# A change to a kernel

A Trainium2 kernel in raw Bass. Each change is traced through the code before it is run; then its result is given, and at the end why.

## The inputs

From the reference program:

~~~python
kernel_name = 'mk_vit_tower_d1_tok_img1024_r4_512eac'
~~~

The reference program's inputs, by name, type and shape:

~~~text
x: float32 [64, 3, 96, 96]
L0_tok_W: float32 [256, 768]
L0_tok_b: float32 [256]
L0_tok_cls_token: float32 [1, 1, 256]
L0_tok_pos_enc: float32 [1, 37, 256]
L0_attn_wq: float32 [256, 256]
L0_attn_wk: float32 [256, 256]
L0_attn_wv: float32 [256, 256]
L0_attn_wo: float32 [256, 256]
L0_attn_w1: float32 [256, 704]
L0_attn_w2: float32 [704, 256]
L0_attn_w3: float32 [256, 704]
L0_attn_ln1_g: float32 [256]
L0_attn_ln1_b: float32 [256]
L0_attn_ln2_g: float32 [256]
L0_attn_ln2_b: float32 [256]
L0_ffn_gate_wi: float32 [256, 1024]
L0_ffn_gate_bi: float32 [1024]
L0_ffn_gate_wo: float32 [1024, 256]
L0_ffn_gate_bo: float32 [256]
L0_ffn_exp_wi: float32 [8, 256, 1024]
L0_ffn_exp_bi: float32 [8, 1024]
L0_ffn_exp_wo: float32 [8, 1024, 256]
L0_ffn_exp_bo: float32 [8, 256]
~~~

## The kernel

This version passes the check below. Parts that the changes do not touch are left out, as marked.

~~~python
from contextlib import ExitStack
import concourse.bass as bass
from concourse import mybir
import numpy as np
F32 = mybir.dt.float32
BF16 = mybir.dt.bfloat16
U32 = mybir.dt.uint32
ALU = mybir.AluOpType
ACT = mybir.ActivationFunctionType
AX = mybir.AxisListType
P = 128
IMAGES, CH, SIDE, PATCH = 64, 3, 96, 16
GRID = SIDE // PATCH
SEQ = GRID * GRID + 1
D = 256
DM = D // P
HEADS, HD = 16, 16
HIDDEN = 704
GLU = [min(P, HIDDEN - P * i) for i in range((HIDDEN + P - 1) // P)]
EXPERTS, FF = 8, 1024
FT = FF // P
PK = CH * PATCH * PATCH // P
GROUPS = 4
GI = IMAGES // GROUPS
GT = GI * SEQ
HALF = GT // 2
TILES = [(a, min(P, GT - a)) for a in range(0, GT, P)]
NT = len(TILES)
BATCHES = (range(0, 3), range(3, NT))
PAIRS = GI // 2
PITCH = 64
TOKENS = IMAGES * SEQ
SLOTS = 64
EBUFS = 4
CHUNKS = TOKENS // SLOTS
ROW = D + EXPERTS
LAMBDA, ALPHA = 1.0507009873554805, 1.6732632423543772
LA = LAMBDA * ALPHA
EPS = 1e-5
NEG = -1.0e30
STORES = 2
PRIMED = 16
C_ID, C_TRI, C_MASK = 0, P, 2 * P
C_COS = C_MASK + 8 * SEQ
C_SIN = C_COS + NT * HD
C_IOTA = C_SIN + NT * HD
C_TOK = C_IOTA + NT * EXPERTS
C_HEAD = C_TOK + NT
C_PAR = C_HEAD + 4
C_PAD = C_PAR + 2
C_LNLA = C_PAD + SLOTS
C_ALL = C_LNLA + 1
def constants():
# ... lines 54 to 57 left out
    key = np.tile(np.arange(SEQ), 8)
# ... lines 59 to 75 left out
DENSE = [0, 1, 2, 3]
SCORE = [4, 6]
PATCH_STEPS = range(0, CH)
EMBED_STEPS = (4, 7)
# ... lines 80 to 94 left out
def each_tile(kind):
    return [(kind, t) for t in range(NT)]
def back_jobs(front):
    def halves(turned, kinds, per):
        return [j for n in range(2) for j in [(turned, t) for t in BATCHES[n]] + [(k, n * per + f) for f in range(per) for k in kinds]]
    return (
        list(attention_steps(front)) + each_tile("wo") + [("embed", i) for i in range(len(EMBED_STEPS), 2 * DM)] * front
        + halves("a2", ("glu", "up"), len(GLU)) + each_tile("w2") + each_tile("token") * front + halves("y", ("gate",), FT) + each_tile("logit")
        + (each_tile("a1") + each_tile("qk") + [("v", i) for i in range(PAIRS // 2)]) * front + [("pos", 0)] + each_tile("qkT") * front
    )
FIRST_JOBS = (
    [("patch", i) for i in range(2 * PK)] + [("embed", i) for i in range(2 * DM)] + each_tile("token") + each_tile("a1") + each_tile("qk")
    + [("v", i) for i in range(PAIRS // 2)] + each_tile("qkT")
)
def expert_steps():
    yield from (("xT", 0), ("xT", 1), ("mid", 0))
    for e in range(EXPERTS):
        if e + 2 < EXPERTS:
            yield ("xT", e + 2)
        if e + 1 < EXPERTS:
            yield ("mid", e + 1)
        yield ("down", e)
        if e:
            yield ("back", e - 1)
    yield ("back", EXPERTS - 1)
SETUP_JOBS = [("wt", i) for i in range(PK)] + [("small", 0), ("posT", 0)]
class Banks:
    def __init__(self):
        self.uses = [0] * 8
        self.jobs = {}
        self.turn = 0
        self.scores = 0
        self.section("setup", SETUP_JOBS, 1)
        self.section("first", FIRST_JOBS, 1)
        self.section("loop", back_jobs(True), GROUPS - 1)
        self.section("last", back_jobs(False), 1)
        self.section("count", [("all", 0)], 1)
        self.section("expert", list(expert_steps()), 0)
# ... lines 133 to 146 left out
        for job, (bank, before) in placed.items():
            self.jobs[(name,) + job] = (bank, base[bank] + before, count[bank])
        self.uses = [u + times * c for u, c in zip(base, count)]
    def bank(self, name, *job):
        return self.jobs[(name,) + job][0]
    def vacant(self, name, *job, g=0):
        bank, before, per = self.jobs[(name,) + job]
        return g * per + before
    def filled(self, name, *job, g=0):
        return self.vacant(name, *job, g=g) + 1
    emptied = filled
def build(nc, x, tok_W, tok_b, cls_token, pos_enc, wq, wk, wv, wo, w1, w2, w3, ln1_g, ln1_b, ln2_g, ln2_b,
# ... lines 159 to 161 left out
    with ctx:
        def sb(name, shape, dt=F32):
            return ctx.enter_context(nc.sbuf_tensor(name, shape, dt))
        def sem(name):
            return ctx.enter_context(nc.semaphore(name))
        rows = nc.dram_tensor("token_rows", [TOKENS + SLOTS, ROW], F32, kind="Internal").ap()
        lists = nc.dram_tensor("expert_lists", [EXPERTS * TOKENS, 1], U32, kind="Internal").ap()
        con = sb("con", [P, C_ALL])
        ident = con[:, C_ID:C_ID + P]
# ... lines 171 to 173 left out
        ones = sb("ones", [P, P])
        small_rows = sb("small_rows", [P, P])
        small = sb("small", [P, P])
        WT = sb("WT", [P, PK, D])
# ... lines 178 to 185 left out
        gwi_s = gate_area[:, 0:DM * FF].rearrange("p (k n) -> p k n", k=DM)
        gwo_s = gate_area[:, DM * FF:].rearrange("p (f n) -> p f n", f=FT)
        gbo_s = sb("gbo_s", [P, D])
        S_TB, S_CLS, S_G1, S_B1, S_G2, S_B2 = 0, 2, 4, 6, 8, 10
        S_GB = 12
        S_EB = S_GB + FT
        S_EO = S_EB + EXPERTS * FT
        S_ROWS = S_EO + EXPERTS * DM
        gate_exp_bias = sb("gate_exp_bias", [P, FT])
        gate_lin_bias = sb("gate_lin_bias", [P, FT])
        XC = PATCH * SIDE
        EW = DM * FF
        VN, KN = PAIRS * D, 2 * DM * 4 * 2 * SEQ
        arena = sb("arena", [P, 2 * XC + VN + KN])
        xin = arena[:, 0:2 * XC].rearrange("p (c n) -> p c n", c=2)
        V = arena[:, 2 * XC:2 * XC + VN].rearrange("p (i n) -> p i n", i=PAIRS)
# ... lines 202 to 225 left out
        probsT = sb("probsT", [P, 2, 2, 4 * P])
# ... lines 227 to 232 left out
        th = sb("th", [P, 4, HALF])
# ... lines 234 to 256 left out
        ewi = [a[:, 0:EW].rearrange("p (k n) -> p k n", k=DM) for a in expert_areas]
        ewo = [a[:, EW:2 * EW].rearrange("p (f n) -> p f n", f=FT) for a in expert_areas]
        most = sb("most", [P, 1])
        flag_u = sb("flag_u", [P, 1], U32)
        slot_tok = sb("slot_tok", [SLOTS, EXPERTS], U32)
        pad_row = sb("pad_row", [P, SLOTS], U32)
        zero_rows = sb("zero_rows", [SLOTS, ROW])
        xg = probs[:].rearrange("p a h n -> p (a h n)")[0:SLOTS, 0:EXPERTS * ROW].rearrange("p (b n) -> p b n", b=EXPERTS)
        turned = swapped[:].rearrange("p a n -> p (a n)")
        xT, dT = (turned[:, i * 2 * DM * SLOTS:(i + 1) * 2 * DM * SLOTS].rearrange("p (b m n) -> p b m n", b=2, m=DM) for i in range(2))
        ye = turned[0:SLOTS, 4 * DM * SLOTS:4 * DM * SLOTS + 2 * D].rearrange("p (b n) -> p b n", b=2)
        pre, ee, el = (qk[:, i, :].rearrange("p (f n) -> p f n", f=FT) for i in range(3))
        ehT = qk[:, 3:5, :].rearrange("p b (f n) -> p b f n", f=FT)
        ps = ctx.enter_context(nc.psum_tensor("ps", [P, 8, 512], F32))
        full = [sem(f"bank_filled{b}") for b in range(8)]
        free = [sem(f"bank_emptied{b}") for b in range(8)]
        waits_passed = sem("waits_passed")
# ... lines 274 to 276 left out
        small_in = sem("small_in")
# ... lines 278 to 303 left out
        row_out = sem("row_stored")
        list_out = sem("list_stored")
        flag_ready = sem("flag_ready")
        slots_in = sem("slots_in")
        gathered = [sem(f"rows_gathered{e}") for e in range(EXPERTS)]
        ew_in = [sem(f"expert_weights_in{b}") for b in range(EBUFS)]
        pre_ready = sem("expert_pre_ready")
        act_ready = sem("expert_act_ready")
        added = [sem(f"expert_rows_added{e}") for e in range(EXPERTS)]
        def bank(*job):
            return ps[:, banks.bank(*job), :]
        def turns_of(job, g):
            return g if job[0] in ("loop", "expert") else 0
        def full_of(eng, *job, g=0):
            eng.wait_ge(full[banks.bank(*job)], banks.filled(*job, g=turns_of(job, g)))
        def read_of(eng, *job, g=0):
            eng.wait_ge(free[banks.bank(*job)], banks.emptied(*job, g=turns_of(job, g)))
        def all_read(eng, S, kind, indices, g=0):
            last = {banks.bank(S, kind, i): i for i in indices}
            alone(eng)
            for i in last.values():
                read_of(eng, S, kind, i, g=g)
        def vacant_for(eng, *job, g=0):
            eng.wait_ge(free[banks.bank(*job)], banks.vacant(*job, g=turns_of(job, g)))
        def alone(eng):
            eng.sem_inc(waits_passed, 1)
        def filled(ins, *job):
            ins.then_inc(full[banks.bank(*job)], 1)
        def emptied(ins, *job):
            ins.then_inc(free[banks.bank(*job)], 1)
        def expert_passes(eng, body):
            body(0)
            eng.wait_ge(flag_ready, 1)
            more = eng.value_load(flag_u[0:1, 0:1], min_val=0, max_val=1)
            with eng.If(more > 0):
                with eng.Fori(1, CHUNKS) as c:
                    body(c)
        E = "expert"
        LAST = GROUPS - 1
        x_rows = x.rearrange("b c (n r) w -> c b n (r w)", r=PATCH)
        block = ctx.enter_context(nc.Block())
        def store(eng, dst, src, g, done):
            whole = NT - 1
            a, n = TILES[whole]
            eng.dma_start(dst[bass.ds(g * GT, whole * P), :].rearrange("(t p) d -> p t d", p=P), src[:, 0:whole, :]).then_inc(done, 16)
            eng.dma_start(dst[bass.ds(g * GT + a, n), :], src[0:n, whole, :]).then_inc(done, 16)
        @block.sync
        def _(sp):
# ... lines 352 to 357 left out
            pos_nat = h0[0:SEQ, 0, :]
            sp.dma_start(pos_nat, pos_enc[0]).then_inc(small_in, 16)
            for at, v in ((S_TB, tok_b), (S_G1, ln1_g), (S_B1, ln1_b), (S_G2, ln2_g), (S_B2, ln2_b), (S_GB, gate_bi)):
                n = v.shape[0] // P
                sp.dma_start(small_rows[at:at + n, :], v.rearrange("(n p) -> n p", p=P)).then_inc(small_in, 16)
            sp.dma_start(small_rows[S_CLS:S_CLS + DM, :], cls_token[0, 0, :].rearrange("(n p) -> n p", p=P)).then_inc(small_in, 16)
            sp.dma_start(small_rows[S_EB:S_EB + EXPERTS * FT, :], exp_bi.rearrange("e (n p) -> (e n) p", p=P)).then_inc(small_in, 16)
            sp.dma_start(small_rows[S_EO:S_EO + EXPERTS * DM, :], exp_bo.rearrange("e (n p) -> (e n) p", p=P)).then_inc(small_in, 16)
            sp.dma_start(wqk_s[:, :, 0:D], wq.rearrange("(k p) n -> p k n", p=P)).then_inc(weight_in, 16)
            sp.dma_start(wqk_s[:, :, D:2 * D], wk.rearrange("(k p) n -> p k n", p=P)).then_inc(weight_in, 16)
            sp.dma_start(wv_s[:], wv.rearrange("(k p) n -> p k n", p=P)).then_inc(weight_in, 16)
            sp.dma_start(wo_s[:], wo.rearrange("(k p) n -> p k n", p=P)).then_inc(weight_in, 16)
            sp.dma_start(w1_s, w1.rearrange("(k p) n -> p k n", p=P)).then_inc(weight_in, 16)
            sp.dma_start(w3_s, w3.rearrange("(k p) n -> p k n", p=P)).then_inc(weight_in, 16)
# ... lines 372 to 375 left out
            sp.dma_start(gwo_s, gate_wo.rearrange("(k p) n -> p k n", p=P)).then_inc(weight_in, 16)
            sp.dma_start(gbo_s[:], gate_bo.rearrange("(a n) -> a n", a=1).to_broadcast([P, D])).then_inc(weight_in, 16)
            sp.wait_ge(const_ready, 3)
            sp.dma_start(rows[TOKENS:TOKENS + SLOTS, :], zero_rows[:]).then_inc(row_out, 16)
            def load_patches(g, more):
                sp.wait_ge(xp_ready, g * CH + 1)
                alone(sp)
                sp.dma_start(xin[0:GI * GRID, 0, :], x_rows[2, bass.ds(g * GI, GI)]).then_inc(x_in[2], 16)
                if more:
                    sp.wait_ge(xp_ready, g * CH + 2)
                    alone(sp)
                    sp.dma_start(xin[0:GI * GRID, 1, :], x_rows[1, bass.ds((g + 1) * GI, GI)]).then_inc(x_in[1], 16)
                    sp.wait_ge(xp_ready, g * CH + 3)
                    alone(sp)
                    sp.dma_start(xin[0:GI * GRID, 0, :], x_rows[0, bass.ds((g + 1) * GI, GI)]).then_inc(x_in[0], 16)
            def store_group(g):
                for t in range(NT):
                    read_of(sp, "loop", "w2", t, g=g)
                    alone(sp)
                store(sp, out, H2, g, h2_out)
                sp.wait_ge(weights_ready, g + 1)
                alone(sp)
                store(sp, rows, y, g, row_out)
# ... lines 399 to 402 left out
            load_patches(LAST, False)
            store_group(LAST - 1)
            def load_expert(e):
                sp.dma_start(ewi[e % EBUFS], exp_wi[e].rearrange("(k p) n -> p k n", p=P)).then_inc(ew_in[e % EBUFS], 16)
                sp.dma_start(ewo[e % EBUFS], exp_wo[e].rearrange("(f p) n -> p f n", p=P)).then_inc(ew_in[e % EBUFS], 16)
            full_of(sp, "last", "out", 2 * PAIRS - 1)
            load_expert(0)
            full_of(sp, "last", "w2", NT - 1)
            load_expert(1)
            full_of(sp, "last", "logit", NT - 1)
            load_expert(2)
            load_expert(3)
            sp.wait_ge(list_out, PRIMED + 16 * 2 * NT * (GROUPS + 1))
            def body(c):
                if not isinstance(c, int):
                    for e in range(EBUFS):
                        full_of(sp, E, "down", e + EBUFS, g=c - 1)
                        alone(sp)
                        load_expert(e)
                    for e in range(EXPERTS):
                        sp.wait_ge(added[e], PRIMED + 16 * c)
                        alone(sp)
                sp.dma_start(slot_tok[:], lists.rearrange("(e t) o -> t e o", e=EXPERTS)[bass.ds(c * SLOTS, SLOTS), :, 0],
                             allow_slow_non_contiguous=True).then_inc(slots_in, 16)
                for e in range(EBUFS, EXPERTS):
                    full_of(sp, E, "down", e - EBUFS, g=c)
                    alone(sp)
                    load_expert(e)
# ... lines 431 to 434 left out
        def _(pe):
            def turn_tiles(S, job, src, g, f, tiles=range(NT)):
                for t in tiles:
                    a, n = TILES[t]
                    vacant_for(pe, S, job, t, g=g)
                    ready = {"a1": z1_ready, "a2": z2_ready, "y": y_ready}[job]
                    pe.wait_ge(ready, f * NT + t + 1)
                    for m in range(DM):
                        mm = pe.transpose(bank(S, job, t)[:, m * P:m * P + n], src[0:n, t, m * P:(m + 1) * P], ident[0:n, 0:n])
                    filled(mm, S, job, t)
            pe.wait_ge(con_in, 16)
            pe.wait_ge(tokw_in, 16)
            wnat = patT.rearrange("p k n -> p (k n)")[:, 0:DM * PK * P].rearrange("p (m f) -> p m f", m=DM)
            for k in range(PK):
                vacant_for(pe, "setup", "wt", k)
                for m in range(DM):
                    mm = pe.transpose(bank("setup", "wt", k)[:, m * P:(m + 1) * P], wnat[:, m, k * P:(k + 1) * P], ident)
                filled(mm, "setup", "wt", k)
            pe.wait_ge(small_in, 16 * 10)
            vacant_for(pe, "setup", "small", 0)
            filled(pe.transpose(bank("setup", "small", 0)[:, 0:S_ROWS], small_rows[0:S_ROWS, :], ident[0:S_ROWS, 0:S_ROWS]), "setup", "small", 0)
            vacant_for(pe, "setup", "posT", 0)
            for m in range(DM):
                mm = pe.transpose(bank("setup", "posT", 0)[:, m * SEQ:(m + 1) * SEQ], h0[0:SEQ, 0, m * P:(m + 1) * P], ident[0:SEQ, 0:SEQ])
            filled(mm, "setup", "posT", 0)
            pe.wait_ge(setup_done, 2)
            def patch(S, g, f, i):
                k, side = i // 2, i % 2
                c, upper = k // 2, k % 2
                if i % 4 == 0:
                    pe.wait_ge(xp_ready, f * CH + c + 1)
                vacant_for(pe, S, "patch", i, g=g)
                for j in range(3):
                    mm = pe.transpose(bank(S, "patch", i)[:, j * GI * GRID:(j + 1) * GI * GRID], xp[0:GI * GRID, upper, 3 * side + j, :],
                                      ident[0:GI * GRID, 0:GI * GRID])
                filled(mm, S, "patch", i)
            def embed(S, g, i):
                n, m = i // DM, i % DM
                vacant_for(pe, S, "embed", i, g=g)
                if i == 0:
                    all_read(pe, S, "patch", range(2 * PK), g)
                for k in range(PK):
                    mm = pe.matmul(bank(S, "embed", i)[:, 0:HALF], WT[:, k, m * P:(m + 1) * P], patT[:, k, n * HALF:(n + 1) * HALF],
                                   start=(k == 0), stop=(k == PK - 1))
                filled(mm, S, "embed", i)
            def tokens(S, g):
                for t, (a, n) in enumerate(TILES):
                    vacant_for(pe, S, "token", t, g=g)
                    if t in (0, 2):
                        all_read(pe, S, "embed", range(2 * DM if t else DM), g)
                    for m in range(DM):
                        mm = pe.transpose(bank(S, "token", t)[0:n, m * P:(m + 1) * P], h0T[:, m, a:a + n], ident)
                    filled(mm, S, "token", t)
# ... lines 488 to 505 left out
            def turn_queries(S, g, f):
                for t, (a, n) in enumerate(TILES):
                    vacant_for(pe, S, "qkT", t, g=g)
                    pe.wait_ge(qk_ready, f * NT + t + 1)
                    for m in range(2 * DM):
                        mm = pe.transpose(bank(S, "qkT", t)[:, m * P:m * P + n], qk[0:n, t, m * P:(m + 1) * P], ident[0:n, 0:n])
                    filled(mm, S, "qkT", t)
                all_read(pe, S, "qkT", range(NT), g)
            def position(S, g):
                vacant_for(pe, S, "pos", 0, g=g)
                pe.wait_ge(sel_ready, g + 1)
                before = bank(S, "pos", 0)[:, 0:NT * EXPERTS].rearrange("p (t e) -> p t e", e=EXPERTS)
                pe.matmul(before, tri, sel[:], start=True, stop=False, skip_group_check=True)
                for back in range(1, NT):
                    pe.matmul(before[:, back:NT, :], ones[:], sel[:, 0:NT - back, :], start=False, stop=False, skip_group_check=True)
                filled(pe.matmul(before, ones[:], selcum[:].rearrange("p (a e) -> p a e", a=1).to_broadcast([P, NT, EXPERTS]),
                                 start=False, stop=True, skip_group_check=True), S, "pos", 0)
            def back(S, g, front):
                for kind, i in attention_steps(front):
                    if kind == "patch":
# ... lines 526 to 605 left out
                for t, (a, n) in enumerate(TILES):
                    vacant_for(pe, S, "logit", t, g=g)
                    if t in (0, 2):
                        pe.wait_ge(hid_ready, g * 2 * FT + (FT if t == 0 else 2 * FT))
                    for f in range(FT):
                        mm = pe.matmul(bank(S, "logit", t)[0:n, 0:D], hidT[:, f, a:a + n], gwo_s[:, f, :], start=(f == 0), stop=(f == FT - 1))
# ... lines 612 to 630 left out
            def body(c):
                for kind, e in expert_steps():
                    vacant_for(pe, E, kind, e, g=c)
                    to = bank(E, kind, e)
                    if kind == "xT":
                        pe.wait_ge(gathered[e], 16 * (c + 1))
                        alone(pe)
                        for m in range(DM):
                            mm = pe.transpose(to[:, m * SLOTS:(m + 1) * SLOTS], xg[:, e, m * P:(m + 1) * P], ident[0:SLOTS, 0:SLOTS])
                    elif kind == "mid":
                        pe.wait_ge(ew_in[e % EBUFS], 32 * (c * (EXPERTS // EBUFS) + e // EBUFS + 1))
                        alone(pe)
                        read_of(pe, E, "xT", e, g=c)
                        for f in range(FT):
                            for k in range(DM):
                                mm = pe.matmul(to[:, f * SLOTS:(f + 1) * SLOTS], ewi[e % EBUFS][:, k, f * P:(f + 1) * P], xT[:, e % 2, k, :],
                                               start=(k == 0), stop=(k == DM - 1))
                    elif kind == "down":
                        pe.wait_ge(act_ready, c * EXPERTS + e + 1)
                        for m in range(DM):
                            for f in range(FT):
                                mm = pe.matmul(to[:, m * SLOTS:(m + 1) * SLOTS], ewo[e % EBUFS][:, f, m * P:(m + 1) * P], ehT[:, e % 2, f, :],
                                               start=(f == 0), stop=(f == FT - 1))
                    else:
                        read_of(pe, E, "down", e, g=c)
                        alone(pe)
                        for m in range(DM):
                            mm = pe.transpose(to[0:SLOTS, m * P:(m + 1) * P], dT[:, e % 2, m, :], ident)
                    filled(mm, E, kind, e)
            expert_passes(pe, body)
        @block.scalar
        def _(act):
            def turned(S, job, dst, g, scale=None, bias=None, tiles=range(NT)):
                for t in tiles:
                    a, n = TILES[t]
                    full_of(act, S, job, t, g=g)
                    if scale is None:
                        last = act.activation(dst[:, :, a:a + n], bank(S, job, t)[:, 0:DM * P].rearrange("p (m n) -> p m n", m=DM)[:, :, 0:n], ACT.Copy)
                    else:
                        for m in range(DM):
                            last = act.activation(dst[:, m, a:a + n], bank(S, job, t)[:, m * P:m * P + n], ACT.Identity,
                                                  scale=small[:, scale + m:scale + m + 1], bias=small[:, bias + m:bias + m + 1])
                    emptied(last, S, job, t)
# ... lines 674 to 676 left out
            def pixels(S, g, f, c):
                act.wait_ge(x_in[c], 16 * (f + 1))
                if c:
                    full_of(act, S, "patch", 4 * c - 1, g=g)
                for upper in range(2):
                    last = act.activation(xp[0:GI * GRID, upper, :, :].rearrange("p w (r x) -> p r w x", x=PATCH),
                                          xin[0:GI * GRID, c % 2, upper * 8 * SIDE:(upper + 1) * 8 * SIDE].rearrange("p (r w x) -> p r w x", w=GRID, x=PATCH),
                                          ACT.Copy)
                last.then_inc(xp_ready, 1)
            def patch(S, g, i):
                k, side = i // 2, i % 2
                full_of(act, S, "patch", i, g=g)
                dst = patT[:, k, :].rearrange("p (b s) -> p b s", s=SEQ)[:, :, 1:SEQ].rearrange("p b (n w) -> p b n w", w=GRID)
                src = bank(S, "patch", i)[:, 0:3 * GI * GRID].rearrange("p (w b n) -> p w b n", w=3, b=GI)
                for j in range(3):
                    last = act.activation(dst[:, :, :, 3 * side + j], src[:, j, :, :], ACT.Copy)
                emptied(last, S, "patch", i)
            def tokens(S, g):
                for t, (a, n) in enumerate(TILES):
                    full_of(act, S, "token", t, g=g)
                    if S == "loop":
                        read_of(act, S, "w2", t, g=g)
                    emptied(act.activation(h0[0:n, t, :], bank(S, "token", t)[0:n, 0:D], ACT.Copy), S, "token", t)
            def project(S, g):
                turned(S, "a1", a1T, g, S_G1, S_B1)
                for i in range(PAIRS // 2):
                    full_of(act, S, "v", i, g=g)
                    emptied(act.activation(V[:, 2 * i:2 * i + 2, :].rearrange("p a n -> p (a n)"), bank(S, "v", i), ACT.Copy), S, "v", i)
                for t, (a, n) in enumerate(TILES):
                    full_of(act, S, "qkT", t, g=g)
                    src = bank(S, "qkT", t).rearrange("p (m n) -> p m n", m=2 * DM)
                    act.activation(kT[:, :, a:a + n], src[:, DM:2 * DM, 0:n], ACT.Copy).then_inc(kT_ready, 1)
                    emptied(act.activation(qT[:, :, a:a + n], src[:, 0:DM, 0:n], ACT.Copy, scale=float(HD) ** -0.5), S, "qkT", t)
            def back(S, g, front):
                if front:
                    pixels(S, g, g + 1, 0)
                for s in range(PAIRS + 3):
# ... lines 714 to 729 left out
                    if s >= 3:
# ... lines 731 to 736 left out
                        src = ps[:, b:b + 2, 0:2 * 2 * SEQ].rearrange("p j (m e c) -> p m j e c", m=DM, e=2)
                        act.activation(even[:, i % 2, :, :].rearrange("p m (j c) -> p m j c", j=2), src[:, :, :, 0, :], ACT.Copy, scale=con[:, C_PAR:C_PAR + 1]).then_inc(even_ready, 1)
                for i in range(2 * len(GLU)):
                    f = i % len(GLU)
# ... lines 741 to 743 left out
                    if i >= 4:
                        read_of(act, S, "up", i - 4, g=g)
                    act.activation(th[0:GLU[f], i % 4, :], bank(S, "glu", i)[0:GLU[f], 0:HALF], ACT.Tanh, scale=0.5).then_inc(th_ready, 1)
                if front:
                    tokens(S, g)
                for i in range(2 * FT):
# ... lines 750 to 756 left out
                    act.activation(lin[:, i % 3, :], bank(S, "gate", i)[:, 0:HALF], ACT.Relu, scale=LAMBDA,
                                   bias=gate_lin_bias[:, f:f + 1]).then_inc(free[banks.bank(S, "gate", i)], 1)
                if front:
                    project(S, g)
# ... lines 761 to 775 left out
            def body(c):
                for kind, e in expert_steps():
                    if kind == "xT":
                        full_of(act, E, "xT", e, g=c)
                        emptied(act.activation(xT[:, e % 2, :, :].rearrange("p m n -> p (m n)"), bank(E, "xT", e)[:, 0:DM * SLOTS], ACT.Copy), E, "xT", e)
                    elif kind == "mid":
                        read_of(act, E, "mid", e, g=c)
                        act.activation(ee, pre, ACT.Exp, bias=con[:, C_LNLA:C_LNLA + 1])
                        act.activation(el, pre, ACT.Relu, scale=LAMBDA).then_inc(pre_ready, 1)
            expert_passes(act, body)
        @block.gpsimd
        def _(pool):
            pool.memset(ones[:], 1.0).then_inc(const_ready, 1)
            pool.memset(zero_rows[:], 0.0).then_inc(const_ready, 1)
            pool.memset(probs[:], 0.0)
# ... lines 791 to 801 left out
            pool.dma_start(lists.rearrange("(q c s) o -> q c (s o)", s=SLOTS, c=4),
                           pad_row[0:quarter, :].rearrange("q (a s) -> q a s", a=1).to_broadcast([quarter, 4, SLOTS])).then_inc(list_out, 16)
            pad = SLOTS // EXPERTS
            for b in range(EXPERTS):
                pool.dma_start(out[TOKENS + b * pad:TOKENS + (b + 1) * pad, :], zero_rows[0:pad, 0:D]).then_inc(added[b], 16)
            def inverse_deviation(which, g):
                for b, tiles in enumerate(BATCHES):
                    done = (g * 4 + which) * 2 + b + 1
                    own = slice(tiles[0], tiles[-1] + 1)
                    pool.wait_ge(var_ready, done)
                    alone(pool)
                    pool.tensor_scalar(var_eps[:, own], mv[:, own, 1], EPS, None, ALU.add).then_inc(pool_step, 1)
                    pool.wait_ge(pool_step, done)
                    pool.tensor_tensor(rstd[:, own], var_eps[:, own], minus_half[:, own], ALU.pow).then_inc(rstd_ready, 1)
            def project(S, g, f):
                for t in range(NT):
                    read_of(pool, S, "a1", t, g=g)
                alone(pool)
                pool.tensor_copy(a1P.rearrange("p m (i n) -> p m i n", n=PITCH)[:, :, :, 0:SEQ],
                                 a1T[:].rearrange("p m (i n) -> p m i n", n=SEQ)).then_inc(a1P_ready, 1)
                for t, (a, n) in enumerate(TILES):
                    read_of(pool, S, "qk", t, g=g)
                    pool.tensor_tensor(qk[0:n, t, :], qk[0:n, t, :], swapped[0:n, t % 2, :], ALU.add).then_inc(qk_ready, 1)
            def spread_keys(S, g, i):
                last_tile = min(NT - 1, ((i + 1) * 2 * SEQ - 1) // P)
                pool.wait_ge(kT_ready, g * NT + last_tile + 1)
                if i >= 2:
                    full_of(pool, S, "score", i - 2, g=g)
                for m in range(DM):
                    last = pool.tensor_tensor(
                        kx[:, i % 2, m, :, :],
                        kT[:, m:m + 1, i * 2 * SEQ:(i + 1) * 2 * SEQ].to_broadcast([P, 4, 2 * SEQ]),
                        con[:, C_HEAD:C_HEAD + 4].rearrange("p (h a) -> p h a", a=1).to_broadcast([P, 4, 2 * SEQ]), ALU.mult)
                last.then_inc(kx_ready, 1)
            def list_tile(t):
                n = TILES[t][1]
                for k in range(2):
                    pool.indirect_dma_start(out=lists, out_offset=bass.IndirectOffsetOnAxis(ap=dest[0:n, k, t:t + 1], axis=0),
                                            in_=tok[0:n, t:t + 1], in_offset=None, bounds_check=EXPERTS * TOKENS - 1,
                                            oob_is_err=False).then_inc(list_out, 16)
            def back(S, g, front):
                spread_keys(S, g, 0)
                for s in range(PAIRS):
# ... lines 845 to 847 left out
                    pool.tensor_tensor(probs[:, s % 3, :, 0:SEQ], probs[:, s % 3, :, 0:SEQ],
                                       share[:, s % 2, :].rearrange("p (h a) -> p h a", a=1).to_broadcast([P, 16, SEQ]),
                                       ALU.mult).then_inc(probs_ready, 1)
                    if s == 2:
                        pool.wait_ge(dest_ready, g + 1)
# ... lines 853 to 857 left out
                for t, (a, n) in enumerate(TILES):
                    read_of(pool, S, "wo", t, g=g)
                    pool.tensor_tensor(res[0:n, t, :], h0[0:n, t, :], h1[0:n, t, :], ALU.add).then_inc(res_ready, 1)
                inverse_deviation(3, g)
                if front:
# ... lines 863 to 876 left out
            def body(c):
                pool.wait_ge(slots_in, 16 * (c + 1))
                alone(pool)
                for e in range(EXPERTS):
                    pool.indirect_dma_start(out=xg[:, e, :], out_offset=None, in_=rows,
                                            in_offset=bass.IndirectOffsetOnAxis(ap=slot_tok[:, e:e + 1], axis=0)).then_inc(gathered[e], 16)
                for e in range(EXPERTS):
                    read_of(pool, E, "back", e, g=c)
                    if e:
                        pool.wait_ge(added[e - 1], PRIMED + 16 * (c + 1))
                    alone(pool)
                    pool.indirect_dma_start(out=out, out_offset=bass.IndirectOffsetOnAxis(ap=slot_tok[:, e:e + 1], axis=0),
                                            in_=ye[:, e % 2, :], in_offset=None, compute_op=ALU.add).then_inc(added[e], 16)
                pool.wait_ge(added[EXPERTS - 1], PRIMED + 16 * (c + 1))
            expert_passes(pool, body)
        @block.vector
        def _(dve):
            class Chain:
                def __init__(self, before):
                    self.before, self.n = before, 0
                def step(self, ins):
                    ins.then_inc(a_step, 1)
                    self.n += 1
                def wait(self):
                    dve.wait_ge(a_step, self.before + self.n)
            FIRST_STEPS, LOOP_STEPS = 5, 39
            def norm(which, dst, src, chain, ready, g, product=None):
                def statistics(t):
                    n = TILES[t][1]
                    return dve.bn_stats(stats[0:n, t, :], src[0:n, t, :])
# ... lines 907 to 945 left out
            dve.tensor_copy(tokf[:], con[:, C_TOK:C_TOK + NT])
            dve.tensor_copy(pad_row[:], con[:, C_PAD:C_PAD + SLOTS]).then_inc(const_ready, 1)
            full_of(dve, "setup", "small", 0)
            dve.tensor_copy(small[:, 0:S_ROWS], bank("setup", "small", 0)[:, 0:S_ROWS]).then_inc(free[banks.bank("setup", "small", 0)], 1)
            read_of(dve, "setup", "small", 0)
            dve.tensor_scalar(gate_exp_bias[:], small[:, S_GB:S_GB + FT], con[:, C_LNLA:C_LNLA + 1], None, ALU.add)
# ... lines 952 to 960 left out
            def embed(S, g, i):
                n, m = i // DM, i % DM
                full_of(dve, S, "embed", i, g=g)
                dst = h0T[:, m, n * HALF:(n + 1) * HALF].rearrange("p (b s) -> p b s", s=SEQ)
                src = bank(S, "embed", i)[:, 0:HALF].rearrange("p (b s) -> p b s", s=SEQ)
                dve.tensor_copy(dst[:, :, 0:1], posT[:, m:m + 1, 0:1].to_broadcast([P, GI // 2, 1]))
                emptied(dve.tensor_tensor(dst[:, :, 1:SEQ], src[:, :, 1:SEQ],
                                          posT[:, m:m + 1, 1:SEQ].to_broadcast([P, GI // 2, SEQ - 1]), ALU.add), S, "embed", i)
# ... lines 969 to 975 left out
                    def table(at):
                        return con[0:n, at + t * HD:at + (t + 1) * HD].rearrange("p (a c) -> p a c", a=1)
# ... lines 978 to 982 left out
            def hidden(S, g, half):
                for i in range(half * FT, (half + 1) * FT):
                    n, f = i // FT, i % FT
                    read_of(dve, S, "gate", i, g=g)
                    dve.scalar_tensor_tensor(hidT[:, f, n * HALF:(n + 1) * HALF], ex[:, i % 3, :], LA, lin[:, i % 3, :], ALU.subtract, ALU.min).then_inc(hid_ready, 1)
            def back(S, g, front):
# ... lines 989 to 1014 left out
                def attention_sum(t):
                    n = TILES[t][1]
                    full_of(dve, S, "wo", t, g=g)
                    emptied(dve.tensor_tensor(h1[0:n, t, :], bank(S, "wo", t)[0:n, 0:D], u[0:n, t, :], ALU.add), S, "wo", t)
# ... lines 1019 to 1032 left out
                def unit_sum(t):
                    n = TILES[t][1]
                    dve.wait_ge(res_ready, g * NT + t + 1)
                    full_of(dve, S, "w2", t, g=g)
                    emptied(dve.tensor_tensor(H2[0:n, t, :], bank(S, "w2", t)[0:n, 0:D], res[0:n, t, :], ALU.add), S, "w2", t)
# ... lines 1038 to 1068 left out
                ch.step(dve.tensor_tensor(wts[:], v8[:, :, 0:2], vinv[:].to_broadcast([P, NT, 2]), ALU.mult))
                dve.tensor_tensor(sel[:], pick[:, 0, :, :], pick[:, 1, :, :], ALU.add).then_inc(sel_ready, 1)
                ch.wait()
                for k in range(2):
                    ins = dve.tensor_tensor(part[:, k, :, :], pick[:, k, :, :], wts[:, :, k:k + 1].to_broadcast([P, NT, EXPERTS]), ALU.mult)
                ch.step(ins)
                ch.wait()
                dve.tensor_tensor(y[:, :, D:ROW], part[:, 0, :, :], part[:, 1, :, :], ALU.add).then_inc(weights_ready, 1)
                dve.wait_ge(weights_ready, g + 1)
                full_of(dve, S, "pos", 0, g=g)
# ... lines 1079 to 1090 left out
                ch.wait()
                dve.tensor_scalar(tokf[:], tokf[:], float(GT), None, ALU.add).then_inc(dest_ready, 1)
                assert not front or ch.n == LOOP_STEPS, ch.n
            for i in range(2 * DM):
# ... lines 1095 to 1105 left out
            full_of(dve, "count", "all", 0)
            dve.tensor_reduce(most[:], bank("count", "all", 0)[:, 0:EXPERTS], AX.X, ALU.max).then_inc(free[banks.bank("count", "all", 0)], 1)
            read_of(dve, "count", "all", 0)
            dve.tensor_scalar(flag_u[:], most[:], float(SLOTS), None, ALU.is_gt).then_inc(flag_ready, 1)
            def body(c):
                for kind, e in expert_steps():
                    if kind == "xT":
                        continue
                    full_of(dve, E, kind, e, g=c)
                    if kind == "mid":
                        bias = small[:, S_EB + e * FT:S_EB + (e + 1) * FT].rearrange("p (f a) -> p f a", a=1)
                        emptied(dve.tensor_tensor(pre, bank(E, "mid", e)[:, 0:FT * SLOTS].rearrange("p (f n) -> p f n", f=FT),
                                                  bias.to_broadcast([P, FT, SLOTS]), ALU.add), E, "mid", e)
                        dve.wait_ge(pre_ready, c * EXPERTS + e + 1)
                        dve.scalar_tensor_tensor(ehT[:, e % 2, :, :], ee, LA, el, ALU.subtract, ALU.min).then_inc(act_ready, 1)
                    elif kind == "down":
                        bias = small[:, S_EO + e * DM:S_EO + (e + 1) * DM].rearrange("p (m a) -> p m a", a=1)
                        emptied(dve.tensor_tensor(dT[:, e % 2, :, :], bank(E, "down", e)[:, 0:DM * SLOTS].rearrange("p (m n) -> p m n", m=DM),
                                                  bias.to_broadcast([P, DM, SLOTS]), ALU.add), E, "down", e)
                    else:
                        if e >= 2:
                            dve.wait_ge(added[e - 2], PRIMED + 16 * (c + 1))
                        elif not isinstance(c, int):
                            dve.wait_ge(added[EXPERTS - 2 + e], PRIMED + 16 * c)
                        emptied(dve.tensor_scalar(ye[:, e % 2, :], bank(E, "back", e)[0:SLOTS, 0:D],
                                                  xg[:, e, D + e:D + e + 1], None, ALU.mult), E, "back", e)
            expert_passes(dve, body)
_INS = ['x', 'L0_tok_W', 'L0_tok_b', 'L0_tok_cls_token', 'L0_tok_pos_enc', 'L0_attn_wq', 'L0_attn_wk', 'L0_attn_wv', 'L0_attn_wo',
        'L0_attn_w1', 'L0_attn_w2', 'L0_attn_w3', 'L0_attn_ln1_g', 'L0_attn_ln1_b', 'L0_attn_ln2_g', 'L0_attn_ln2_b',
        'L0_ffn_gate_wi', 'L0_ffn_gate_bi', 'L0_ffn_gate_wo', 'L0_ffn_gate_bo', 'L0_ffn_exp_wi', 'L0_ffn_exp_bi', 'L0_ffn_exp_wo', 'L0_ffn_exp_bo']
def kernel(**inputs):
    import numpy as _np
# ... lines 1138 to 1142 left out
    for name in _INS:
        a = _np.ascontiguousarray(inputs[name])
        arrays[f"in_{name}"] = a
        args.append(nc.dram_tensor(f"in_{name}", a.shape, _mybir.dt.from_np(a.dtype), kind="ExternalInput").ap())
    arrays["const"] = constants()
    args.append(nc.dram_tensor("const", arrays["const"].shape, F32, kind="ExternalInput").ap())
    args.append(nc.dram_tensor("out_0", (TOKENS + SLOTS, D), F32, kind="ExternalOutput").ap())
# ... lines 1150 to 1153 left out
~~~

## The check

Each version is built for the chip and then run in the instruction-level simulator with its race detector on. The run must end, and the outputs must be finite and agree with the reference within bounds. A version can fail by a data race, a semaphore race, a deadlock, NaN or inf, wrong values, a read of memory that it has not written, or a refusal by the build. The simulator fills memory that was never written with NaN and refuses most reads of bytes that still belong to an earlier tile. The race detector takes semaphore waits and drains, with what follows from them, as order. Queue order serves between TensorE's matmuls and transposes, except in the row-tile case below; on another engine it does not order a compute instruction's write after an earlier compute instruction's read, whatever the distance. It also counts as data races, when nothing orders them, two engines on one PSUM bank and 32-partition quadrant, reads included; two matmuls from different row tiles of one tiling mode into one bank and quadrant; and two Pool instructions in which different Q7 cores both read or both write the same 16 partitions, the cores being counted from each operand's start partition. A wait on an engine's compute instruction covers its earlier compute instructions. Most reads of SBUF or PSUM bytes last written under another tensor's name are refused, padding included.

## Change 1, to the kernel above

~~~diff
--- before.py
+++ after.py
@@ -107,16 +107,16 @@
     + [("v", i) for i in range(PAIRS // 2)] + each_tile("qkT")
 )
 def expert_steps():
-    yield from (("xT", 0), ("xT", 1), ("mid", 0))
+    yield from (("xT", 0), ("xT", 1), ("mid", 0), ("mid", 1), ("hid", 0))
     for e in range(EXPERTS):
         if e + 2 < EXPERTS:
             yield ("xT", e + 2)
         if e + 1 < EXPERTS:
-            yield ("mid", e + 1)
+            yield ("mid", 2 * e + 2)
+            yield ("mid", 2 * e + 3)
         yield ("down", e)
-        if e:
-            yield ("back", e - 1)
-    yield ("back", EXPERTS - 1)
+        if e + 1 < EXPERTS:
+            yield ("hid", e + 1)
 SETUP_JOBS = [("wt", i) for i in range(PK)] + [("small", 0), ("posT", 0)]
 class Banks:
     def __init__(self):
@@ -189,8 +189,7 @@
         S_TB, S_CLS, S_G1, S_B1, S_G2, S_B2 = 0, 2, 4, 6, 8, 10
         S_GB = 12
         S_EB = S_GB + FT
-        S_EO = S_EB + EXPERTS * FT
-        S_ROWS = S_EO + EXPERTS * DM
+        S_ROWS = S_EB + EXPERTS * FT
         gate_exp_bias = sb("gate_exp_bias", [P, FT])
         gate_lin_bias = sb("gate_lin_bias", [P, FT])
         XC = PATCH * SIDE
@@ -263,8 +262,10 @@
         zero_rows = sb("zero_rows", [SLOTS, ROW])
         xg = probs[:].rearrange("p a h n -> p (a h n)")[0:SLOTS, 0:EXPERTS * ROW].rearrange("p (b n) -> p b n", b=EXPERTS)
         turned = swapped[:].rearrange("p a n -> p (a n)")
-        xT, dT = (turned[:, i * 2 * DM * SLOTS:(i + 1) * 2 * DM * SLOTS].rearrange("p (b m n) -> p b m n", b=2, m=DM) for i in range(2))
-        ye = turned[0:SLOTS, 4 * DM * SLOTS:4 * DM * SLOTS + 2 * D].rearrange("p (b n) -> p b n", b=2)
+        xT = turned[:, 0:2 * DM * SLOTS].rearrange("p (b m n) -> p b m n", b=2, m=DM)
+        ye = turned[0:SLOTS, 2 * DM * SLOTS:2 * DM * SLOTS + 2 * D].rearrange("p (b n) -> p b n", b=2)
+        raw = th[:].rearrange("p b n -> p (b n)")[0:SLOTS, 0:FF]
+        ebo = probsT[:].rearrange("p a r n -> p (a r n)")[0:1, :].rearrange("p (e n) -> p e n", e=EXPERTS)
         pre, ee, el = (qk[:, i, :].rearrange("p (f n) -> p f n", f=FT) for i in range(3))
         ehT = qk[:, 3:5, :].rearrange("p b (f n) -> p b f n", f=FT)
         ps = ctx.enter_context(nc.psum_tensor("ps", [P, 8, 512], F32))
@@ -307,6 +308,8 @@
         slots_in = sem("slots_in")
         gathered = [sem(f"rows_gathered{e}") for e in range(EXPERTS)]
         ew_in = [sem(f"expert_weights_in{b}") for b in range(EBUFS)]
+        ebo_in = sem("expert_biases_in")
+        raw_ready = sem("expert_raw_ready")
         pre_ready = sem("expert_pre_ready")
         act_ready = sem("expert_act_ready")
         added = [sem(f"expert_rows_added{e}") for e in range(EXPERTS)]
@@ -362,7 +365,6 @@
                 sp.dma_start(small_rows[at:at + n, :], v.rearrange("(n p) -> n p", p=P)).then_inc(small_in, 16)
             sp.dma_start(small_rows[S_CLS:S_CLS + DM, :], cls_token[0, 0, :].rearrange("(n p) -> n p", p=P)).then_inc(small_in, 16)
             sp.dma_start(small_rows[S_EB:S_EB + EXPERTS * FT, :], exp_bi.rearrange("e (n p) -> (e n) p", p=P)).then_inc(small_in, 16)
-            sp.dma_start(small_rows[S_EO:S_EO + EXPERTS * DM, :], exp_bo.rearrange("e (n p) -> (e n) p", p=P)).then_inc(small_in, 16)
             sp.dma_start(wqk_s[:, :, 0:D], wq.rearrange("(k p) n -> p k n", p=P)).then_inc(weight_in, 16)
             sp.dma_start(wqk_s[:, :, D:2 * D], wk.rearrange("(k p) n -> p k n", p=P)).then_inc(weight_in, 16)
             sp.dma_start(wv_s[:], wv.rearrange("(k p) n -> p k n", p=P)).then_inc(weight_in, 16)
@@ -406,6 +408,7 @@
                 sp.dma_start(ewi[e % EBUFS], exp_wi[e].rearrange("(k p) n -> p k n", p=P)).then_inc(ew_in[e % EBUFS], 16)
                 sp.dma_start(ewo[e % EBUFS], exp_wo[e].rearrange("(f p) n -> p f n", p=P)).then_inc(ew_in[e % EBUFS], 16)
             full_of(sp, "last", "out", 2 * PAIRS - 1)
+            sp.dma_start(ebo, exp_bo.rearrange("(a e) n -> a e n", a=1)).then_inc(ebo_in, 16)
             load_expert(0)
             full_of(sp, "last", "w2", NT - 1)
             load_expert(1)
@@ -450,7 +453,7 @@
                 for m in range(DM):
                     mm = pe.transpose(bank("setup", "wt", k)[:, m * P:(m + 1) * P], wnat[:, m, k * P:(k + 1) * P], ident)
                 filled(mm, "setup", "wt", k)
-            pe.wait_ge(small_in, 16 * 10)
+            pe.wait_ge(small_in, 16 * 9)
             vacant_for(pe, "setup", "small", 0)
             filled(pe.transpose(bank("setup", "small", 0)[:, 0:S_ROWS], small_rows[0:S_ROWS, :], ident[0:S_ROWS, 0:S_ROWS]), "setup", "small", 0)
             vacant_for(pe, "setup", "posT", 0)
@@ -638,24 +641,28 @@
                         for m in range(DM):
                             mm = pe.transpose(to[:, m * SLOTS:(m + 1) * SLOTS], xg[:, e, m * P:(m + 1) * P], ident[0:SLOTS, 0:SLOTS])
                     elif kind == "mid":
-                        pe.wait_ge(ew_in[e % EBUFS], 32 * (c * (EXPERTS // EBUFS) + e // EBUFS + 1))
+                        x, half = e // 2, e % 2
+                        if half == 0:
+                            pe.wait_ge(ew_in[x % EBUFS], 32 * (c * (EXPERTS // EBUFS) + x // EBUFS + 1))
+                            alone(pe)
+                            read_of(pe, E, "xT", x, g=c)
+                        for k in range(DM):
+                            mm = pe.matmul(to[0:SLOTS, :], xT[:, x % 2, k, :], ewi[x % EBUFS][:, k, half * FF // 2:(half + 1) * FF // 2],
+                                           start=(k == 0), stop=(k == DM - 1))
+                    elif kind == "hid":
                         alone(pe)
-                        read_of(pe, E, "xT", e, g=c)
+                        pe.wait_ge(raw_ready, 2 * (c * EXPERTS + e) + 2)
+                        alone(pe)
                         for f in range(FT):
-                            for k in range(DM):
-                                mm = pe.matmul(to[:, f * SLOTS:(f + 1) * SLOTS], ewi[e % EBUFS][:, k, f * P:(f + 1) * P], xT[:, e % 2, k, :],
-                                               start=(k == 0), stop=(k == DM - 1))
-                    elif kind == "down":
+                            mm = pe.transpose(to[:, f * SLOTS:(f + 1) * SLOTS], raw[:, f * P:(f + 1) * P], ident[0:SLOTS, 0:SLOTS])
+                    else:
                         pe.wait_ge(act_ready, c * EXPERTS + e + 1)
-                        for m in range(DM):
-                            for f in range(FT):
-                                mm = pe.matmul(to[:, m * SLOTS:(m + 1) * SLOTS], ewo[e % EBUFS][:, f, m * P:(m + 1) * P], ehT[:, e % 2, f, :],
-                                               start=(f == 0), stop=(f == FT - 1))
-                    else:
-                        read_of(pe, E, "down", e, g=c)
+                        if e == 0:
+                            pe.wait_ge(ebo_in, 16)
                         alone(pe)
-                        for m in range(DM):
-                            mm = pe.transpose(to[0:SLOTS, m * P:(m + 1) * P], dT[:, e % 2, m, :], ident)
+                        pe.matmul(to[0:SLOTS, 0:D], ones[0:1, 0:SLOTS], ebo[:, e, :], start=True, stop=False)
+                        for f in range(FT):
+                            mm = pe.matmul(to[0:SLOTS, 0:D], ehT[:, e % 2, f, :], ewo[e % EBUFS][:, f, :], start=False, stop=(f == FT - 1))
                     filled(mm, E, kind, e)
             expert_passes(pe, body)
         @block.scalar
@@ -779,7 +786,11 @@
                         full_of(act, E, "xT", e, g=c)
                         emptied(act.activation(xT[:, e % 2, :, :].rearrange("p m n -> p (m n)"), bank(E, "xT", e)[:, 0:DM * SLOTS], ACT.Copy), E, "xT", e)
                     elif kind == "mid":
-                        read_of(act, E, "mid", e, g=c)
+                        full_of(act, E, "mid", e, g=c)
+                        half = slice(e % 2 * FF // 2, (e % 2 + 1) * FF // 2)
+                        act.activation(raw[:, half], bank(E, "mid", e)[0:SLOTS, :], ACT.Copy).then_inc(raw_ready, 1)
+                    elif kind == "hid":
+                        read_of(act, E, "hid", e, g=c)
                         act.activation(ee, pre, ACT.Exp, bias=con[:, C_LNLA:C_LNLA + 1])
                         act.activation(el, pre, ACT.Relu, scale=LAMBDA).then_inc(pre_ready, 1)
             expert_passes(act, body)
@@ -881,7 +892,7 @@
                     pool.indirect_dma_start(out=xg[:, e, :], out_offset=None, in_=rows,
                                             in_offset=bass.IndirectOffsetOnAxis(ap=slot_tok[:, e:e + 1], axis=0)).then_inc(gathered[e], 16)
                 for e in range(EXPERTS):
-                    read_of(pool, E, "back", e, g=c)
+                    read_of(pool, E, "down", e, g=c)
                     if e:
                         pool.wait_ge(added[e - 1], PRIMED + 16 * (c + 1))
                     alone(pool)
@@ -1109,26 +1120,22 @@
             dve.tensor_scalar(flag_u[:], most[:], float(SLOTS), None, ALU.is_gt).then_inc(flag_ready, 1)
             def body(c):
                 for kind, e in expert_steps():
-                    if kind == "xT":
+                    if kind not in ("hid", "down"):
                         continue
                     full_of(dve, E, kind, e, g=c)
-                    if kind == "mid":
+                    if kind == "hid":
                         bias = small[:, S_EB + e * FT:S_EB + (e + 1) * FT].rearrange("p (f a) -> p f a", a=1)
-                        emptied(dve.tensor_tensor(pre, bank(E, "mid", e)[:, 0:FT * SLOTS].rearrange("p (f n) -> p f n", f=FT),
-                                                  bias.to_broadcast([P, FT, SLOTS]), ALU.add), E, "mid", e)
+                        emptied(dve.tensor_tensor(pre, bank(E, "hid", e).rearrange("p (f n) -> p f n", f=FT),
+                                                  bias.to_broadcast([P, FT, SLOTS]), ALU.add), E, "hid", e)
                         dve.wait_ge(pre_ready, c * EXPERTS + e + 1)
                         dve.scalar_tensor_tensor(ehT[:, e % 2, :, :], ee, LA, el, ALU.subtract, ALU.min).then_inc(act_ready, 1)
-                    elif kind == "down":
-                        bias = small[:, S_EO + e * DM:S_EO + (e + 1) * DM].rearrange("p (m a) -> p m a", a=1)
-                        emptied(dve.tensor_tensor(dT[:, e % 2, :, :], bank(E, "down", e)[:, 0:DM * SLOTS].rearrange("p (m n) -> p m n", m=DM),
-                                                  bias.to_broadcast([P, DM, SLOTS]), ALU.add), E, "down", e)
                     else:
                         if e >= 2:
                             dve.wait_ge(added[e - 2], PRIMED + 16 * (c + 1))
                         elif not isinstance(c, int):
                             dve.wait_ge(added[EXPERTS - 2 + e], PRIMED + 16 * c)
-                        emptied(dve.tensor_scalar(ye[:, e % 2, :], bank(E, "back", e)[0:SLOTS, 0:D],
-                                                  xg[:, e, D + e:D + e + 1], None, ALU.mult), E, "back", e)
+                        emptied(dve.tensor_scalar(ye[:, e % 2, :], bank(E, "down", e)[0:SLOTS, 0:D],
+                                                  xg[:, e, D + e:D + e + 1], None, ALU.mult), E, "down", e)
             expert_passes(dve, body)
 _INS = ['x', 'L0_tok_W', 'L0_tok_b', 'L0_tok_cls_token', 'L0_tok_pos_enc', 'L0_attn_wq', 'L0_attn_wk', 'L0_attn_wv', 'L0_attn_wo',
         'L0_attn_w1', 'L0_attn_w2', 'L0_attn_w3', 'L0_attn_ln1_g', 'L0_attn_ln1_b', 'L0_attn_ln2_g', 'L0_attn_ln2_b',
~~~

### Trace

1. Hunks in order.
- `expert_steps`: new order xT0, xT1, mid0, mid1, hid0, then per expert xT(e+2), mid(2e+2), mid(2e+3), down(e), hid(e+1). `back` is gone.
- `S_EO` is gone; `S_ROWS` = 12+8+64 = 84.
- `dT` is gone, `ye` moves inside `swapped`, `raw` is a view of `th`, `ebo` a view of `probsT`.
- Semaphores `ebo_in` and `raw_ready` are added.
- SP: the exp_bo load into `small_rows` is removed; an `ebo` load follows the last "out" wait.
- PE: `small_in` threshold 10 becomes 9; mid is x-stationary, in two halves; hid transposes `raw`; down forms [64,256] with a bias matmul.
- ACT: mid copies PSUM to `raw` and increments `raw_ready`; hid runs the exp and relu.
- Pool: `read_of` moves from "back" to "down".
- DVE: handles only hid and down; mid is skipped.

2. Setup counts. Increments of `small_in`: pos_nat 1, the loop 6, cls 1, S_EB 1, so 9, matching `16 * 9`. The transpose reads `small_rows[0:84]`, rows 0-11, 12-19 and 20-83. The gate-bias and S_EB positions do not move. Closed, apart from setup lines left out.

3. Views. `raw` needs 1024 elements and `th` has 4*296 = 1184 per partition. `ebo` needs 8*256 = 2048 and `probsT` has 2*2*512 = 2048. `xT` takes 0:256 of `swapped`, `ye` 256:768 of 1024. All stay under their tensor's own name.

4. Does the `ebo` DMA overwrite live probabilities? It follows `full_of(sp, "last", "out", 2 * PAIRS - 1)`. A wait on PE's final out job covers PE's earlier reads of `probsT`, and those reads had waited for its writers. PE waits `ebo_in` 16 before its first down. Closed.

5. Operand legality. Mid: stationary `xT` [128,64], moving `ewi` [128,512] and output [64,512] F32, exactly one 2 KiB bank. Down: stationary `ones[0:1,0:64]`, moving `ebo` [1,256], both from partition 0. Then `ehT` [128,64] by `ewo` [128,256], with start only on the bias matmul. hid: `raw` [64,128] against a 64x64 identity gives [128,64], eight times 64 = 512 columns. ACT and DVE may read PSUM. These fit the rules.

6. Is single-buffered `raw` overwritten early? ACT writes mid2 after `full_of(act, E, "mid", 2)`; PE issues hid0 before mid2, and the wait on mid2 covers hid0. PE's hid0 needs `raw_ready` 2, hid1 needs 4, hid7 needs 16; ACT supplies two per expert. Closed.

7. `ehT`: DVE rewrites slot 0 for hid2 after `full_of` hid2, which PE issues after down0. `xT` slot 0 for expert 2 is written after PE's xT2, which follows mid1, the last reader of expert 0. `pre` for hid1 is rewritten after DVE has waited `pre_ready` 1, given after ACT's exp and relu. No early overwrite here.

8. Bank accounting. PE starts every job with `vacant_for(pe, E, kind, e, g=c)`, a wait on `free[bank]` for the number of earlier jobs there. It ends with `filled(mm, E, kind, e)`. Which instruction increments `free` for each kind?
- xT: ACT, `emptied(... E, "xT", e)`.
- hid: DVE, `emptied(... E, "hid", e)`.
- down: DVE, `emptied(... E, "down", e)`.
- mid: ACT's copy is `act.activation(raw[:, half], bank(E, "mid", e)[0:SLOTS, :], ACT.Copy).then_inc(raw_ready, 1)`. It increments `raw_ready` only.

9. Could another line release mid's bank? The old release was DVE's `emptied(..., E, "mid", e)`, which is now the hid one. DVE's loop has `if kind not in ("hid", "down"): continue`. PE's hid branch has two `alone(pe)`, which increment `waits_passed`. Pool and SP never touch mid. So 16 mid fills per pass give no `free` increment.

10. Could the allocator leave mid out of the count? The middle of `section` is left out, but `filled` returns `vacant(...) + 1` and `emptied = filled`. One number serves both semaphores. PE increments `full` once for each mid, so later `full_of` thresholds on that bank have to count it. `vacant_for` then counts it in `free` too. Were it not counted, later full waits would pass early instead, so the omission would not become harmless.

11. Does the kernel reach a reuse? Body 0 always runs. It holds 8 xT + 16 mid + 8 hid + 8 down = 40 jobs on at most 8 banks, so reuse follows. If all eight rotated: xT0, xT1, mid0, mid1, hid0, xT2, mid2, mid3 would fill them, down0 and hid1 take xT's banks, and xT3 would meet mid0's bank. With base B, it needs `free` ≥ B+1 while the value stays B. With four banks, mid0's bank is met again sooner, at mid2. The exact placement is in left-out lines, but some job must follow a mid.

12. What follows the block? PE stops at that `vacant_for`. ACT then waits in `full_of` for the job PE never fills, DVE waits for the next hid or down, and Pool waits in `read_of(pool, E, "down", e)`. No later instruction can add to that bank's `free`, since every release of a later job on it needs PE. Missing increments only delay, so they let no bank be overwritten early.

13. Remaining: Pool's scatter waits on down's `emptied`, the DVE write of `ye`. For e ≥ 2, DVE waits `added[e-2]` at 32 in pass 0 before rewriting the slot. `ewo` reloads wait on full "down", the final weight reader. Whether `section` accepts kind "hid" cannot be read from the printed lines; it is not assumed to refuse.

14. Ranking: the missing release of mid's bank is met on every schedule, inside the unconditional first expert pass. No race or wrong operand was found ahead of it. The forecast is a hang, with PE waiting for a `free` count that nobody supplies.

Verdict before the run: it deadlocks (chance of passing: 4 in 100).

### Result

The version deadlocked.

~~~text
DeadlockException: Deadlock detected!
simulate(): machine quiescent with 20 timeline(s) still parked — deadlock:
  core 0 I-220: parked on SemWait { wait: SyncWait { sync_type: semaphore, id: 102, ant_name: Some("bank_filled2"), wait_mode: sem_ge_imm, wait_value: Some(143), wait_reg: None }, receive_overhead_ns: 0 }
  core 0 I-2409: parked on SemWait { wait: SyncWait { sync_type: semaphore, id: 115, ant_name: Some("bank_emptied7"), wait_mode: sem_ge_imm, wait_value: Some(1), wait_reg: None }, receive_overhead_ns: 12 }
  core 0 I-3901: parked on SemWait { wait: SyncWait { sync_type: semaphore, id: 107, ant_name: Some("bank_filled7"), wait_mode: sem_ge_imm, wait_value: Some(2), wait_reg: None }, receive_overhead_ns: 8 }
[cut]
~~~

## Trying a fix

Steps 8 to 12 found it: likely PE at I-2409 wants `bank_emptied7` at 1, a mid's missing release, so `bank_filled7` never reaches 2 for I-3901; `bank_filled2` at 143 is a later fill likely stuck behind it. The message is cut. ACT's mid copy must increment `free`.

~~~diff
--- before.py
+++ after.py
@@ -310,5 +310,4 @@
         ew_in = [sem(f"expert_weights_in{b}") for b in range(EBUFS)]
         ebo_in = sem("expert_biases_in")
-        raw_ready = sem("expert_raw_ready")
         pre_ready = sem("expert_pre_ready")
         act_ready = sem("expert_act_ready")
@@ -652,5 +651,5 @@
                     elif kind == "hid":
                         alone(pe)
-                        pe.wait_ge(raw_ready, 2 * (c * EXPERTS + e) + 2)
+                        read_of(pe, E, "mid", 2 * e + 1, g=c)
                         alone(pe)
                         for f in range(FT):
@@ -789,5 +788,5 @@
                         full_of(act, E, "mid", e, g=c)
                         half = slice(e % 2 * FF // 2, (e % 2 + 1) * FF // 2)
-                        act.activation(raw[:, half], bank(E, "mid", e)[0:SLOTS, :], ACT.Copy).then_inc(raw_ready, 1)
+                        emptied(act.activation(raw[:, half], bank(E, "mid", e)[0:SLOTS, :], ACT.Copy), E, "mid", e)
                     elif kind == "hid":
                         read_of(act, E, "hid", e, g=c)
~~~

Every mid now releases its bank, as xT does. PE's hid waits for the release of mid 2e+1, which covers ACT's earlier copy of mid 2e, so both halves of `raw` are ready and `raw_ready` is not needed. All engines follow one step order, so no new cycle appears. The risk is a fault the hang hid, such as the one-row bias matmul accumulated with 128-row ones, or a left-out placement line. Chance of passing: 85 in 100.

The patched version passed the check.

The pass confirms that a release on ACT's mid copy ends the hang, and that PE's hid may wait on that release instead of `raw_ready`. It was not run on a chip. The patch cures the fault, gives up no overlap and keeps the whole redesign. The forecast's "All engines follow one step order" is false: PE, ACT and DVE walk `expert_steps`, while SP and Pool have loops of their own. The cause's reading of the waits, marked likely, rests on left-out placement lines.

## Why change 1 failed

The deciding rule comes from the code: `vacant_for` demands one release per earlier job of the bank. Before the change, DVE's `emptied(dve.tensor_tensor(pre, ...), E, "mid", e)` gave that release along with the bias sum.

A chip would be harmed too (not run): the Trainium skill's page on debugging hangs lists unsatisfiable semaphore waits as a cause of kernel hangs.

The trace in hindsight. The forecast of a hang was right. Step 8 decided it: mid's copy "increments `raw_ready` only". Step 9 confirmed that no other engine releases the bank, and step 11 that the first pass must reuse one: 8 + 16 + 8 + 8 = 40 jobs on at most eight banks.

Steps 10 and 11 rested in part on the left-out part of `section`; step 11's rotation was only an example. The result settles that the build accepts "hid", which step 13 left open. The patched version keeps the buffer reuse that steps 6 and 7 closed.

To carry over. When a change moves the read of a PSUM bank to another engine or gives it a new semaphore, check for every job kind that some instruction still increments the bank's release count that the next `vacant_for` expects.
